# Hand-over from part 1 to part 2: split clearing semaphores, reordered Pool clears and earlier first loads

A Trainium2 kernel in raw Bass, reviewed for correctness before it was run.

## The reference

~~~python
import numpy as np
import jax
import jax.numpy as jnp
def _softmax(x, axis=-1):
    return jax.nn.softmax(x, axis=axis)
def _gelu(x):
    return jax.nn.gelu(x, approximate=True)
def _silu(x):
    return jax.nn.silu(x)
def _sigmoid(x):
    return jax.nn.sigmoid(x)
def _layernorm(x, axis=-1, eps=1e-05):
    m = jnp.mean(x, axis=axis, keepdims=True)
    v = jnp.var(x, axis=axis, keepdims=True)
    return (x - m) / jnp.sqrt(v + eps)
def _scatter_add(tgt, idx, src, axis=0):
    return tgt.at[idx].add(src)
def _segment_sum(src, seg, n):
    return jax.ops.segment_sum(src, seg, n)
kernel_name = 'mk_sandwich_d1_jaxref_r4_e6cff5'
def setup_inputs(seed: int=0):
    np.random.seed(seed)
    _w = jnp.asarray
    def _L0_attn_setup():
        import math
        import jax, jax.numpy as jnp
        import numpy as np
        A = 256
        H = 16
        HS = A // H
        M = 64
        ITERS = 6
        def split_heads(t):
            B, L, _ = t.shape
            return t.reshape(B, L, H, HS).transpose(0, 2, 1, 3)
        def moore_penrose_pinv(x, num_iter):
            abs_x = jnp.abs(x)
            col = abs_x.sum(axis=-1).max(axis=-1)
            row = abs_x.sum(axis=-2).max(axis=-1)
            z = jnp.swapaxes(x, -1, -2) / (col * row)[..., None, None]
            I = jnp.eye(x.shape[-1], dtype=x.dtype)
            for _ in range(num_iter):
                xz = x @ z
                z = 0.25 * z @ (13.0 * I - xz @ (15.0 * I - xz @ (7.0 * I - xz)))
            return z
        key = jax.random.key(seed)
        ks = jax.random.split(key, 6)
        x = jax.random.normal(ks[0], (4, 1024, A), dtype=jnp.float32)
        s = 1.0 / math.sqrt(A)
        Wk = jax.random.normal(ks[1], (A, A), dtype=jnp.float32) * s
        Wq = jax.random.normal(ks[2], (A, A), dtype=jnp.float32) * s
        Wv = jax.random.normal(ks[3], (A, A), dtype=jnp.float32) * s
        Wo = jax.random.normal(ks[4], (A, A), dtype=jnp.float32) * s
        bo = jnp.zeros((A,), dtype=jnp.float32)
        return {'x': x, 'Wk': Wk, 'Wq': Wq, 'Wv': Wv, 'Wo': Wo, 'bo': bo}
    _L0_attn_in = _L0_attn_setup()
    def _L0_ffn_setup():
        import jax, jax.numpy as jnp
        import numpy as np
        DIM = 256
        def _reference_tuple_inner(x, W_r, W_k, W_v, mu_r, mu_k):
            B, T, C = x.shape
            x_prev = jnp.concatenate([jnp.zeros((B, 1, C), x.dtype), x[:, :-1, :]], axis=1)
            xr = mu_r * x + (1.0 - mu_r) * x_prev
            xk = mu_k * x + (1.0 - mu_k) * x_prev
            r = jax.nn.sigmoid(jnp.einsum('btc,dc->btd', xr, W_r))
            k = jnp.einsum('btc,dc->btd', xk, W_k)
            k_act = jnp.square(jax.nn.relu(k))
            out = r * jnp.einsum('btc,dc->btd', k_act, W_v)
            new_state = x[:, -1, :]
            return (out, new_state)
        key = jax.random.key(seed)
        ks = jax.random.split(key, 6)
        B, T, C = (8, 512, DIM)
        x = jax.random.normal(ks[0], (B, T, C), dtype=jnp.float32)
        s = 1.0 / np.sqrt(C)
        W_r = jax.random.uniform(ks[1], (C, C), jnp.float32, -s, s)
        W_k = jax.random.uniform(ks[2], (C, C), jnp.float32, -s, s)
        W_v = jax.random.uniform(ks[3], (C, C), jnp.float32, -s, s)
        mu_r = jax.random.uniform(ks[4], (C,), jnp.float32)
        mu_k = jax.random.uniform(ks[5], (C,), jnp.float32)
        return {'x': x, 'W_r': W_r, 'W_k': W_k, 'W_v': W_v, 'mu_r': mu_r, 'mu_k': mu_k}
    _L0_ffn_in = _L0_ffn_setup()
    _d = {'L0_attn_x': _L0_attn_in['x'], 'L0_attn_Wk': _L0_attn_in['Wk'], 'L0_attn_Wq': _L0_attn_in['Wq'], 'L0_attn_Wv': _L0_attn_in['Wv'], 'L0_attn_Wo': _L0_attn_in['Wo'], 'L0_attn_bo': _L0_attn_in['bo'], 'L0_ffn_W_r': _L0_ffn_in['W_r'], 'L0_ffn_W_k': _L0_ffn_in['W_k'], 'L0_ffn_W_v': _L0_ffn_in['W_v'], 'L0_ffn_mu_r': _L0_ffn_in['mu_r'], 'L0_ffn_mu_k': _L0_ffn_in['mu_k']}
    _x0 = _d['L0_attn_x']
    _d['L0_attn_x'] = jax.random.normal(jax.random.fold_in(jax.random.key(seed), 1), (8, 2048, 256), dtype=_x0.dtype)
    del _x0
    return _d
def reference(L0_attn_x, L0_attn_Wk, L0_attn_Wq, L0_attn_Wv, L0_attn_Wo, L0_attn_bo, L0_ffn_W_r, L0_ffn_W_k, L0_ffn_W_v, L0_ffn_mu_r, L0_ffn_mu_k):
    def _L0_attn_ref(x, Wk, Wq, Wv, Wo, bo):
        import math
        import jax, jax.numpy as jnp
        import numpy as np
        A = 256
        H = 16
        HS = A // H
        M = 64
        ITERS = 6
        def split_heads(t):
            B, L, _ = t.shape
            return t.reshape(B, L, H, HS).transpose(0, 2, 1, 3)
        def moore_penrose_pinv(x, num_iter):
            abs_x = jnp.abs(x)
            col = abs_x.sum(axis=-1).max(axis=-1)
            row = abs_x.sum(axis=-2).max(axis=-1)
            z = jnp.swapaxes(x, -1, -2) / (col * row)[..., None, None]
            I = jnp.eye(x.shape[-1], dtype=x.dtype)
            for _ in range(num_iter):
                xz = x @ z
                z = 0.25 * z @ (13.0 * I - xz @ (15.0 * I - xz @ (7.0 * I - xz)))
            return z
        B, L, _ = x.shape
        k = split_heads(x @ Wk)
        q = split_heads(x @ Wq)
        v = split_heads(x @ Wv)
        q = q / math.sqrt(HS)
        denom = L // M
        q_l = q.reshape(B, H, M, denom, HS).sum(axis=-2) / denom
        k_l = k.reshape(B, H, M, denom, HS).sum(axis=-2) / denom
        s1 = jax.nn.softmax(jnp.einsum('bhld,bhmd->bhlm', q, k_l), axis=-1)
        s2 = jax.nn.softmax(jnp.einsum('bhmd,bhnd->bhmn', q_l, k_l), axis=-1)
        s3 = jax.nn.softmax(jnp.einsum('bhmd,bhld->bhml', q_l, k), axis=-1)
        z_star = moore_penrose_pinv(s2, ITERS)
        out = s1 @ (z_star @ (s3 @ v))
        out = out.transpose(0, 2, 1, 3).reshape(B, L, A)
        return out @ Wo + bo
    def _L0_ffn_ref(x, W_r, W_k, W_v, mu_r, mu_k):
        import jax, jax.numpy as jnp
        import numpy as np
        DIM = 256
        def _reference_tuple_inner(x, W_r, W_k, W_v, mu_r, mu_k):
            B, T, C = x.shape
            x_prev = jnp.concatenate([jnp.zeros((B, 1, C), x.dtype), x[:, :-1, :]], axis=1)
            xr = mu_r * x + (1.0 - mu_r) * x_prev
            xk = mu_k * x + (1.0 - mu_k) * x_prev
            r = jax.nn.sigmoid(jnp.einsum('btc,dc->btd', xr, W_r))
            k = jnp.einsum('btc,dc->btd', xk, W_k)
            k_act = jnp.square(jax.nn.relu(k))
            out = r * jnp.einsum('btc,dc->btd', k_act, W_v)
            new_state = x[:, -1, :]
            return (out, new_state)
        return _reference_tuple_inner(x, W_r, W_k, W_v, mu_r, mu_k)[0]
    x = L0_attn_x
    x = x + _layernorm(_L0_attn_ref(_layernorm(x, axis=-1), L0_attn_Wk, L0_attn_Wq, L0_attn_Wv, L0_attn_Wo, L0_attn_bo), axis=-1)
    x = x + _layernorm(_L0_ffn_ref(_layernorm(x, axis=-1), L0_ffn_W_r, L0_ffn_W_k, L0_ffn_W_v, L0_ffn_mu_r, L0_ffn_mu_k), axis=-1)
    return x
_drawn_inputs = setup_inputs
def setup_inputs(seed=0):
    import zlib
    import numpy as np
    out = dict(_drawn_inputs(seed))
    spreads = {'L0_attn_bo': (0.0, 0.1)}
    factors = {}
    for name, (base, spread) in spreads.items():
        noise = np.random.default_rng([zlib.crc32(name.encode()), seed]).standard_normal(out[name].shape)
        drawn = base * np.exp(spread * noise) if base else spread * noise
        out[name] = jnp.asarray(drawn.astype(out[name].dtype))
    for name, factor in factors.items():
        out[name] = (out[name] * factor).astype(out[name].dtype)
    return out
~~~

## The kernel before

This version passed the check below.

Parts that the change does not touch are left out, as marked.

~~~python
from contextlib import ExitStack
import concourse.bass as bass
from concourse import mybir
F32 = mybir.dt.float32
F16 = mybir.dt.float16
ALU = mybir.AluOpType
ACT = mybir.ActivationFunctionType
AX = mybir.AxisListType
P = 128
HALF = P // 2
def sandwich(nc, x, Wk, Wq, Wv, Wo, bo, W_r, W_k, W_v, mu_r, mu_k, out):
    B, L, A = x.shape
    H, HS, M, ITERS = 16, 16, 64, 6
    KB = A // P
    HB = H // KB
    PAIRS, PB = H // 2, H // 2 // KB
    CH = 512
    NC, NT = L // CH, CH // P
    DEN = L // M
    TM = P // DEN
    EPS = 1e-5
    QSCALE = HS ** -0.5
    assert HS * HB == P and M == HALF and NC == 4 and NT == 4
    ctx = ExitStack()
    with ctx:
        def sb(name, shape, dt=F32, c=ctx):
            return c.enter_context(nc.sbuf_tensor(name, shape, dt))
        def sem(name):
            return ctx.enter_context(nc.semaphore(name))
        bank = [ctx.enter_context(nc.psum_tensor(f"bank{i}", [P, 512], F32)) for i in range(2)]
        wide = [ctx.enter_context(nc.psum_tensor(f"wide{i}", [P, 1024], F32)) for i in range(2)]
        acc = [ctx.enter_context(nc.psum_tensor(f"acc{i}", [P, 512], F32)) for i in range(2)]
        lm_dram = nc.dram_tensor("landmarks", [B, P, 4 * KB * M], F16).ap()
        zt_dram = nc.dram_tensor("inverse", [B, P, PAIRS * M], F32).ap()
# ... lines 35 to 45 left out
        WS = 16.0
# ... lines 47 to 60 left out
        NCONST = 15
        NW = 7 + 1 + 2
        part1 = ctx.enter_context(ExitStack())
        GR = 4
        ROWS = range(GR)
        NTL = NC * NT
# ... lines 67 to 84 left out
        X = [sb(f"X{s}", [P, PAIRS, M], c=part1) for s in ROWS]
        XT = [sb(f"XT{s}", [P, PAIRS, M], c=part1) for s in ROWS]
# ... lines 87 to 94 left out
        XS, ZS, SS = 64.0, 16.0, 16.0
# ... lines 96 to 120 left out
        STATS = ([("st", 0), ("st", 1)] + [k for s in range(2, GR) for k in (("pw", s - 2), ("st", s))]
# ... lines 122 to 177 left out
        class Norm:
# ... lines 179 to 189 left out
            def stats(self, dve, src, g, c):
# ... lines 191 to 194 left out
                dve.wait_ge(self.stats_made, g + 1)
                if not (isinstance(g, int) and g < self.copies):
                    dve.wait_ge(self.applied, g + 1 - self.copies)
                hold(dve)
# ... lines 199 to 203 left out
                act.wait_ge(self.mv_made, g + 1)
                nc.scalar.activation(self.ln[:, :], self.mv[c % self.copies][:, :, 1], ACT.Ln,
                                     bias=EPS).then_inc(self.ln_made, 1)
                act.wait_ge(self.ln_made, g + 1)
                nc.scalar.activation(self.rstd[c % self.copies][:, :], self.ln[:, :], ACT.Exp,
                                     scale=-0.5).then_inc(self.rstd_made, 1)
            def apply(self, dve, dst, src, g, c):
                dve.wait_ge(self.rstd_made, g + 1)
                k = c % self.copies
                for t in range(NT):
                    ins = nc.vector.tensor_scalar(dst[:, t, :], src[:, t, :], self.mv[k][:, t, 0:1],
                                                  self.rstd[k][:, t:t + 1], ALU.subtract, ALU.mult)
                ins.then_inc(self.applied, 1)
        norm_x = Norm("norm_x", 2)
        norm_y = Norm("norm_y")
        norm_m = Norm("norm_m")
        norm_f = Norm("norm_f")
        setup2 = sem("setup2")
        x_in = [sem(f"x_in{i}") for i in range(2)]
        xhat_read = sem("xhat_read")
        bank_full = [sem(f"bank{i}_full") for i in range(2)]
        bank_drained = [sem(f"bank{i}_drained") for i in range(2)]
        wide_full = [sem(f"wide{i}_full") for i in range(2)]
        wide_drained = [sem(f"wide{i}_drained") for i in range(2)]
        acc_full = [sem(f"acc{i}_full") for i in range(2)]
        acc_drained = [sem(f"acc{i}_drained") for i in range(2)]
        x_hi = sem("x_hi")
        q_hi = sem("q_hi")
        k_hi = sem("k_hi")
        m3_max = sem("m3_max")
        q_bd_in = sem("q_bd_in")
        kA_bd_in = sem("kA_bd_in")
        kE_bd_in = sem("kE_bd_in")
        k_stack_in = sem("k_stack_in")
        q_stack_in = sem("q_stack_in")
        NKS = 3 * 4
        zt_in = sem("zt_in")
# ... lines 241 to 257 left out
        NEXT = ("X", "XA", "R", "A", "B1", "B2", "C1", "C2", "M", "F")
        PRO = [("X", 0), ("X", 1), ("XA", 0), ("R", 0), ("XA", 1), ("A", 0), ("X", 2), ("B1", 0), ("R", 1),
# ... lines 260 to 263 left out
        BODY = [("W", 0), ("D", 0), ("E", 0), ("V", 0), ("X", 0), ("H", 0), ("D", 1), ("O", 0), ("XA", 0),
# ... lines 265 to 274 left out
        LAST = [k for k in BODY if k[0] not in NEXT]
        USES = {"X": (0, 0, 0), "R": (1, 0, 0), "A": (2, 0, 1), "B1": (0, 1, 0), "B2": (0, 1, 0),
# ... lines 277 to 297 left out
        def part2_program(eng, stage):
# ... lines 299 to 302 left out
            with eng.Fori(0, B - 1) as b:
                base = [p + b * n for p, n in zip(pro_n, body_n)]
                at, _ = uses(BODY, base)
                for key in BODY:
                    if key[0] in stage:
                        stage[key[0]](at, b + 1 if key[0] in NEXT else b, key[1])
            base = [p + (B - 1) * n for p, n in zip(pro_n, body_n)]
            at, _ = uses(LAST, base)
# ... lines 311 to 314 left out
        def _(sp):
# ... lines 316 to 320 left out
            for w, src in enumerate([mu_r, mu_k]):
                sp.dma_start(mu[:, w, :], src.rearrange("(k p) -> p k", p=P),
                             allow_slow_non_contiguous=True).then_inc(weights_in, 16)
            with sp.Fori(0, B // GR) as i:
                for s in ROWS:
                    n = i * GR + s
                    sp.wait_ge(p_pooled, i * GR + max(s + 1 - NX1, 0))
                    hold(sp)
                    sp.dma_start(x1in[s % NX1][:, :, :], x[bass.ds(n, 1)].rearrange("a (t p) n -> p (a t) n", p=P))\
                        .then_inc(p_in[s], 16)
                for s in ROWS:
                    n = i * GR + s
                    sp.wait_ge(p_dve, of(dve_steps, i, "lmlo", s))
                    hold(sp)
                    sp.dma_start(lm_dram[bass.ds(n, 1)].rearrange("a p n -> p (a n)"),
                                 lm16[s][:, :, :, :].rearrange("p a k m -> p (a k m)")).then_inc(lm_out, 16)
            sp.wait_ge(lm_out, 16 * B)
            sp.wait_ge(zt_out, 16 * B)
            sp.wait_ge(p_pe, len(pe_steps) * B // GR)
            sp.wait_ge(setup2, 8)
            def load_q(b):
                load_bd(q_bd, False, 0, b, q_bd_in)
                src = lm_dram[bass.ds(b, 1)].rearrange("a p (t w k m) -> p (a t) w k m", t=2, w=2, k=KB)
                for slot, t in enumerate((0, 1, 0)):
                    for h in range(HB):
                        q, j = h // 2, h % 2
                        r = slice(32 * slot + HS * j, 32 * slot + HS * (j + 1))
                        sp.dma_start(q_stack[r, q::PB, j * M:(j + 1) * M],
                                     src[h * HS:(h + 1) * HS, t, 0, :, :]).then_inc(q_stack_in, 16)
            def load_bd(dst, lo, key, b, done):
                n = 2 if lo else 1
                src = lm_dram[bass.ds(b, 1)].rearrange("a p (t w k m) -> p (a t) w k m", t=2, w=2, k=KB)
                for h in range(HB):
                    r = slice(h * HS, (h + 1) * HS)
                    for t in range(n):
                        sp.dma_start(dst[r, t, :, h, :], src[r, t, key, :, :]).then_inc(done, 16)
            def load_x(b, c):
                if not (isinstance(b, int) and c < 2):
                    sp.wait_ge(norm_x.applied, b * NC + c - 1)
                    hold(sp)
                src = x[bass.ds(b, 1), c * CH:(c + 1) * CH, :].rearrange("a (t p) n -> p (a t) n", p=P)
                sp.dma_start(xin[c % 2][:, :, :], src).then_inc(x_in[c % 2], 16)
            def stage_X(at, b, c):
                if c == 0:
                    if not isinstance(b, int):
                        sp.wait_ge(m3_max, b)
                        hold(sp)
                    load_bd(kA_bd, False, 1, b, kA_bd_in)
                    if isinstance(b, int):
                        load_q(b)
                if isinstance(b, int):
                    load_x(b, c)
            def stage_XA(at, b, c):
                if not isinstance(b, int) and c < 2:
                    load_x(b, c + 2)
            def stage_B1(at, b, c):
                for k in range(KB):
                    sp.wait_ge(acc_drained[k], at["A", c].acc + 1)
                hold(sp)
                for slot, src in enumerate((kh, kh, kl)):
                    for q in range(PB):
                        sp.dma_start(k_stack[32 * slot:32 * slot + 32, q::PB, c * CH:(c + 1) * CH],
                                     src[32 * q:32 * q + 32, :, :]).then_inc(k_stack_in, 16)
            def stage_F(at, b, c):
                if c:
                    return
                if not isinstance(b, int):
                    sp.wait_ge(k_bd_free, b)
                    sp.wait_ge(zt_free, b)
                    hold(sp)
                load_bd(kE_bd, True, 1, b, kE_bd_in)
                sp.dma_start(zt[:, :, :].rearrange("p a m -> p (a m)"),
                             zt_dram[bass.ds(b, 1)].rearrange("a p n -> p (a n)")).then_inc(zt_in, 16)
            def stage_W(at, b, c):
                if not isinstance(b, int):
                    load_x(b + 1, 0)
                    load_x(b + 1, 1)
                    sp.wait_ge(q_bd_free, b + 1)
                    hold(sp)
                    load_q(b + 1)
            def stage_E(at, b, c):
                sp.wait_ge(xm_made, b * NC + c)
                hold(sp)
                src = x[bass.ds(b, 1), c * CH:(c + 1) * CH, :].rearrange("a (t p) n -> p (a t) n", p=P)
                sp.dma_start(xres[:, :, :], src).then_inc(res_in[c % 2], 16)
            def stage_GA(at, b, c):
                sp.wait_ge(fin_made, b * NC + c + 1)
                hold(sp)
                dst = out[bass.ds(b, 1), c * CH:(c + 1) * CH, :].rearrange("a (t p) n -> p (a t) n", p=P)
# ... lines 410 to 415 left out
        def _(pool):
# ... lines 417 to 422 left out
            g.memset(neg_sel[:, :, :], 0.0).then_inc(const_made, 1)
            pool.wait_ge(const_made, 6)
            g.affine_select(out=ident[:, :], in_=ident[:, :], compare_op=ALU.not_equal, fill=1.0, base=0,
                            pattern=[[-1, P]], channel_multiplier=1).then_inc(const_made, 1)
            o = M - TM
            g.affine_select(out=pool_w[:, :], in_=pool_w[:, :], compare_op=ALU.is_ge, fill=0.0, base=DEN * o,
                            pattern=[[-DEN, 2 * M - TM]], channel_multiplier=1).then_inc(const_made, 1)
            pool.wait_ge(const_made, 8)
            g.affine_select(out=pool_w[:, :], in_=pool_w[:, :], compare_op=ALU.is_ge, fill=0.0,
                            base=DEN - 1 - DEN * o, pattern=[[DEN, 2 * M - TM]],
                            channel_multiplier=-1).then_inc(const_made, 1)
            g.affine_select(out=head_mask[:, :], in_=head_mask[:, :], compare_op=ALU.is_ge, fill=0.0, base=0,
                            pattern=[[-HS, HB]], channel_multiplier=1).then_inc(const_made, 1)
            pool.wait_ge(const_made, 10)
            g.affine_select(out=head_mask[:, :], in_=head_mask[:, :], compare_op=ALU.is_ge, fill=0.0,
                            base=HS - 1, pattern=[[HS, HB]], channel_multiplier=-1).then_inc(const_made, 1)
            op = ones_pair[:, :].rearrange("p (h d) -> p h d", h=2)
            g.affine_select(out=op, in_=op, compare_op=ALU.is_ge, fill=0.0, base=0,
                            pattern=[[-M, 2], [0, HS]], channel_multiplier=1).then_inc(const_made, 1)
            pool.wait_ge(const_made, 12)
            g.affine_select(out=op, in_=op, compare_op=ALU.is_ge, fill=0.0, base=M - 1,
                            pattern=[[M, 2], [0, HS]], channel_multiplier=-1).then_inc(const_made, 1)
            ns = neg_sel[:, :, :].rearrange("k p (j m) -> k p j m", j=2)
            g.affine_select(out=ns, in_=ns, compare_op=ALU.not_equal, fill=-1.0, base=0,
                            pattern=[[-2, PAIRS], [-1, 2], [0, M]], channel_multiplier=1).then_inc(const_made, 1)
            pool.wait_ge(const_made, 7)
            g.tensor_tensor(eye[:, :], ident[:, 0:M], ident[:, M:P], ALU.add).then_inc(const_made, 1)
            for s in ROWS:
                for t in (XT_bd, ST_bd, ZT_bd):
                    g.memset(t[s][:, :, :, :], 0.0).then_inc(p_zero, 1)
            pool.wait_ge(p_pe, len(pe_steps) * B // GR)
            pool.wait_ge(p_dve, len(dve_steps) * B // GR)
            pool.wait_ge(lm_out, 16 * B)
            pool.wait_ge(zt_out, 16 * B)
            g.memset(q_bd[:, :, :, :, :], 0.0).then_inc(setup2, 1)
            g.memset(kA_bd[:, :, :, :, :], 0.0).then_inc(setup2, 1)
            g.memset(kE_bd[:, :, :, :, :], 0.0).then_inc(setup2, 1)
            g.memset(wbd[:, :, :, :], 0.0).then_inc(setup2, 1)
            g.memset(q_stack[:, :, :], 0.0).then_inc(setup2, 1)
            pool.wait_ge(setup2, 5)
            g.memset(k_stack[3 * 32:P, :, :], 0.0).then_inc(setup2, 1)
            pool.wait_ge(setup2, 6)
            g.memset(k_stack[3 * 32:3 * 32 + 1, :, :], 1.0).then_inc(setup2, 1)
            pool.wait_ge(setup2, 7)
            g.memset(m1T[:, :], 0.0).then_inc(setup2, 1)
            def stage_OA(at, b, c):
                n = b * NC + c
                pool.wait_ge(res_in[c % 2], 16 * (b * 2 + c // 2 + 1))
                pool.wait_ge(norm_y.applied, n + 1)
                pool.wait_ge(fin_made, b * NC + max(c - 2, 0))
                g.tensor_tensor(xm[c % 3][:, :, :], yy[:, :, :], xres[:, :, :],
                                ALU.add).then_inc(xm_made, 1)
            def stage_T(at, b, c):
                u, n = at["T", c].bank, b * NC + c
                pool.wait_ge(xk_made, n)
                pool.wait_ge(carry, n + 1)
                for k in range(KB):
                    pool.wait_ge(bank_drained[k], u + 1)
                g.tensor_tensor(xkT[:, :, :], x2T[:, :, 1:CH + 1], x2T[:, :, 0:CH],
                                ALU.subtract).then_inc(dx_made, 1)
            def stage_GA(at, b, c):
                pool.wait_ge(norm_f.applied, b * NC + c + 1)
                g.tensor_tensor(ob[c % 2][:, :, :], ob[c % 2][:, :, :], xm[c % 3][:, :, :],
                                ALU.add).then_inc(fin_made, 1)
            part2_program(pool, {"OA": stage_OA, "T": stage_T, "GA": stage_GA})
        @block.scalar
        def _(act):
# ... lines 490 to 496 left out
            for w, src in enumerate((wq, wk, wv)):
                sc.activation(w16[:, w, 0, :, :], src[:, :, :], ACT.Copy, scale=WS).then_inc(w16_hi, 1)
            with act.Fori(0, B // GR) as i:
                for s in ROWS:
                    act.wait_ge(p_dve, of(dve_steps, i, "mv", s))
                    sc.activation(ln1[s][:, :], mv1[s][:, :, 1], ACT.Ln, bias=EPS).then_inc(p_act, 1)
                    act.wait_ge(p_act, of(act_steps, i, "ln", s))
                    sc.activation(rstd1[s][:, :], ln1[s][:, :], ACT.Exp, scale=-0.5).then_inc(p_act, 1)
                for s in ROWS:
                    act.wait_ge(p_pe, of(pe_steps, i, "lT", s))
                    sc.activation(xlT[s][:, :, :], pb[s][1][:, 0:KB * M].rearrange("p (k m) -> p k m", k=KB),
                                  ACT.Copy).then_inc(p_act, 1)
                for s in ROWS:
                    act.wait_ge(p_pe, of(pe_steps, i, "qk", s))
                    qk = pb[s][0][:, 0:2 * KB * M].rearrange("p (a k m) -> p a k m", a=2, k=KB)
                    sc.activation(qlT[s][:, 0, :, :], qk[:, 0, :, :], ACT.Copy, scale=QSCALE).then_inc(p_act, 1)
                    sc.activation(qlT[s][:, 1, :, :], qk[:, 1, :, :], ACT.Copy).then_inc(p_act, 1)
                    act.wait_ge(p_act, of(act_steps, i, "kl", s))
                    act.wait_ge(lm_out, 16 * GR * i)
                    sc.activation(lm16[s][:, 0:2, :, :], qlT[s][:, :, :, :], ACT.Copy).then_inc(p_act, 1)
                for s in ROWS:
                    act.wait_ge(p_dve, of(dve_steps, i, "shift", s))
                    sc.activation(X[s][:, :, :], X[s][:, :, :], ACT.Exp).then_inc(p_act, 1)
                for s in ROWS:
                    act.wait_ge(p_pe, of(pe_steps, i, "XT", s))
                    sc.activation(XT[s][:, :, :], pm(pb[s][0]), ACT.Copy).then_inc(p_act, 1)
                    act.wait_ge(p_act, of(act_steps, i, "XT", s))
                    sc.activation(ST_d[s][:, :, 0, :], XT[s][:, :, :], ACT.Copy, scale=XS).then_inc(p_act, 1)
                for s in ROWS:
                    act.wait_ge(p_dve, of(dve_steps, i, "gXT", s))
                    sc.activation(Z_d[s][:, :, 0, :], XT[s][:, :, :], ACT.Copy, scale=ZS).then_inc(p_act, 1)
                    sc.activation(ZT_d[s][:, :, 0, :], X[s][:, :, :], ACT.Copy, scale=ZS).then_inc(p_act, 1)
                def high(name, it, s, dst, src, scale):
                    act.wait_ge(p_pe, of(pe_steps, i, name, it, s))
                    sc.activation(dst[s][:, :, 0, :], pm(src), ACT.Copy, scale=scale).then_inc(p_act, 1)
                for it in range(ITERS):
                    for s in ROWS:
                        high("S", it, s, ST_d, pb[s][0], SS / (XS * ZS))
                    if it < ITERS - 1:
                        for s in ROWS:
                            if it == 0:
                                act.wait_ge(p_dve, of(dve_steps, i, "ZTlo", s))
                            else:
                                act.wait_ge(p_dve, of(dve_steps, i, "ZTlo", it - 1, s))
                            act.wait_ge(p_zero, 3 * GR)
                            for j in range(2):
                                r = slice(j * HALF, (j + 1) * HALF)
                                ins = sc.activation(ZT_bd[s][r, :, :, j * M:(j + 1) * M], ZT_d[s][r, :, :, :], ACT.Copy)
                            ins.then_inc(p_act, 1)
                    for s in ROWS:
                        high("T2", it, s, ST_d, pb[s][1], -1.0 / SS)
# ... lines 548 to 553 left out
                for s in ROWS:
                    n = i * GR + s
                    act.wait_ge(p_dve, of(dve_steps, i, "ZTlo", ITERS - 1, s))
                    hold(act)
                    act.dma_start(zt_dram[bass.ds(n, 1)].rearrange("a p n -> p (a n)"),
                                  X[s][:, :, :].rearrange("p a m -> p (a m)")).then_inc(zt_out, 16)
            act.wait_ge(p_pe, len(pe_steps) * B // GR)
            act.wait_ge(p_dve, len(dve_steps) * B // GR)
            act.wait_ge(lm_out, 16 * B)
            act.wait_ge(zt_out, 16 * B)
            def stage_X(at, b, c):
                if not (isinstance(b, int) and c < 2):
                    act.wait_ge(norm_x.applied, b * NC + c - 1)
                norm_x.root(act, b * NC + c, c)
# ... lines 568 to 587 left out
            def stage_F(at, b, c):
                u = at["F", 0].wide
                for t in range(c * NT, (c + 1) * NT):
                    act.wait_ge(wide_full[t % 2], u + t // 2 + 1)
                    if t >= 2:
                        act.wait_ge(e3_read, b * (NC * NT - 1) + t - 1)
                    sc.activation(e3[t % 2][:, :], wide[t % 2][:, :], ACT.Exp).then_inc(wide_drained[t % 2], 1)
            def stage_W(at, b, c):
                a = at["W", 0].acc
                act.wait_ge(acc_full[0], a + 1)
                sc.activation(uT[:, :], acc[0][:, 0:KB * P], ACT.Copy).then_inc(acc_drained[0], 1)
                act.wait_ge(acc_full[1], a + 1)
                sc.activation(rs3[:, :], acc[1][:, 0:256], ACT.Copy).then_inc(acc_drained[1], 1)
            def stage_V(at, b, c):
                u = at["V", 0].bank
                for j in range(2):
                    r = slice(j * HALF, (j + 1) * HALF)
                    act.wait_ge(bank_full[j], u + 1)
                    act.wait_ge(setup2, 8)
                    sc.activation(wbd[r, :, j, :], bank[j][r, 0:PAIRS * HS].rearrange("p (a d) -> p a d", a=PAIRS),
                                  ACT.Copy).then_inc(bank_drained[j], 1)
            def stage_D(at, b, c):
                u = at["D", c]
                for j in range(2):
                    act.wait_ge(bank_full[j], u.bank + 1)
                    sc.activation(m1T[0:H, j * 256:(j + 1) * 256], bank[j][0:H, 0:256],
                                  ACT.Copy).then_inc(bank_drained[j], 1)
            def stage_E(at, b, c):
                u = at["E", c]
                for j in range(PAIRS // 2):
                    act.wait_ge(wide_full[j % 2], u.wide + j // 2 + 1)
                    sc.activation(p1[:, 2 * j:2 * j + 2, :], wide[j % 2][:, :].rearrange("p (a n) -> p a n", a=2),
                                  ACT.Exp).then_inc(wide_drained[j % 2], 1)
            def stage_H(at, b, c):
                u, n = at["H", c].bank, b * NC + c
                for k in range(KB):
                    act.wait_ge(bank_full[k], u + 1)
# ... lines 625 to 668 left out
        def _(dve):
# ... lines 670 to 683 left out
            with dve.Fori(0, B // GR) as i:
                def done(*k):
                    dve.wait_ge(p_dve, of(dve_steps, i, *k))
                for name, s in STATS:
                    if name == "pw":
                        dve.wait_ge(p_act, of(act_steps, i, "rstd", s))
                        if s >= 2:
                            dve.wait_ge(p_pooled, i * GR + s - 1)
                        v.tensor_tensor(pw[s % 2][:, :].rearrange("p (t c) -> p t c", t=NTL)[:, :, 0:TM],
                                        pool_w[:, M - TM:M].unsqueeze(1).to_broadcast([P, NTL, TM]),
# ... lines 694 to 705 left out
                for s in ROWS:
                    dve.wait_ge(p_pooled, i * GR + s + 1)
                    v.bn_stats(stl[s][:, :], pb[s][0][0:M, 0:A]).then_inc(p_dve, 1)
                    done("stl", s)
# ... lines 710 to 714 left out
                for s in ROWS:
                    dve.wait_ge(p_act, of(act_steps, i, "lm", s))
                    v.tensor_tensor(lm16[s][:, 2:4, :, :], qlT[s][:, :, :, :], lm16[s][:, 0:2, :, :],
                                    ALU.subtract).then_inc(p_dve, 1)
# ... lines 719 to 725 left out
                for s in ROWS:
                    dve.wait_ge(p_pe, of(pe_steps, i, "logits", s))
                    dve.wait_ge(zt_out, 16 * GR * i)
                    v.tensor_reduce(mx[s][:, :], pm(pb[s][1]), AX.X, ALU.max).then_inc(p_dve, 1)
                    done("max", s)
                    v.tensor_tensor(X[s][:, :, :], pm(pb[s][1]), mx[s][:, :].unsqueeze(2).to_broadcast(full),
                                    ALU.subtract).then_inc(p_dve, 1)
                for s in ROWS:
                    dve.wait_ge(p_act, of(act_steps, i, "exp", s))
                    v.tensor_reduce(rsum1[s][:, :], X[s][:, :, :], AX.X, ALU.add).then_inc(p_dve, 1)
                    done("sum", s)
# ... lines 737 to 742 left out
                def low(hi_key, dst, src, scale):
                    dve.wait_ge(p_act, of(act_steps, i, *hi_key))
                    v.scalar_tensor_tensor(out=dst[:, :, 1, :], in0=src, scalar=scale, in1=dst[:, :, 0, :],
                                           op0=ALU.mult, op1=ALU.subtract).then_inc(p_dve, 1)
                def blocks(lo_key, dst, src):
                    dve.wait_ge(p_zero, 3 * GR)
                    done(*lo_key)
                    for j in range(2):
# ... lines 751 to 753 left out
                for s in ROWS:
                    dve.wait_ge(p_act, of(act_steps, i, "XT", s))
                    v.tensor_reduce(rc1[s][:, 1, :], XT[s][:, :, :], AX.X, ALU.add).then_inc(p_dve, 1)
                    low(("XThi", s), ST_d[s], XT[s][:, :, :], XS)
# ... lines 758 to 779 left out
                for it in range(ITERS):
# ... lines 781 to 788 left out
                    for s in ROWS:
                        if it < ITERS - 1:
                            low(("Z", it, s), Z_d[s], pm(pb[s][1]), 0.25 / SS)
                            low(("ZT", it, s), ZT_d[s], pm(pb[s][0]), 0.25 / SS)
                        else:
                            dve.wait_ge(p_pe, of(pe_steps, i, "ZT", it, s))
                            v.tensor_scalar(X[s][:, :, :], pm(pb[s][0]), 0.25 / (SS * ZS), None,
                                            ALU.mult).then_inc(p_dve, 1)
            dve.wait_ge(p_act, len(act_steps) * B // GR)
            dve.wait_ge(p_pe, len(pe_steps) * B // GR)
            dve.wait_ge(lm_out, 16 * B)
            dve.wait_ge(zt_out, 16 * B)
# ... lines 801 to 803 left out
            def stage_XA(at, b, c):
                if not (isinstance(b, int) and c < 2):
                    dve.wait_ge(xhat_read, b * NC + c - 1)
                norm_x.apply(dve, xhat[c % 2], xin[c % 2], b * NC + c, c)
# ... lines 808 to 821 left out
                    v.scalar_tensor_tensor(out=kl[:, k, :], in0=acc[k][:, :], scalar=1.0 / WS, in1=kh[:, k, :],
                                           op0=ALU.mult, op1=ALU.subtract).then_inc(acc_drained[k], 1)
            def row_maxima(at, b, c, half):
                u = at[f"B{half + 1}", c]
                for j in (2 * half, 2 * half + 1):
                    dve.wait_ge(wide_full[j % 2], u.wide + 1)
                    v.tensor_reduce(m3[:, 2 * j:2 * j + 2, c], wide[j % 2][:, :].rearrange("p (a n) -> p a n", a=2),
                                    AX.X, ALU.max).then_inc(wide_drained[j % 2], 1)
            def token_maxima(at, b, c, half):
                u = at[f"C{half + 1}", c]
                for t in (2 * half, 2 * half + 1):
                    dve.wait_ge(wide_full[t % 2], u.wide + 1)
                    v.tensor_reduce(m1[:, c * NT + t, :], wide[t % 2][:, :].rearrange("p (h m) -> p h m", h=H),
                                    AX.X, ALU.max).then_inc(wide_drained[t % 2], 1)
            def stage_M(at, b, c):
                u = at["M", 0]
                dve.wait_ge(wide_drained[1], u.wide)
                v.tensor_reduce(m3m[:, :], m3[:, :, :], AX.X, ALU.max).then_inc(m3_max, 1)
                dve.wait_ge(setup2, 8)
                for k in range(KB):
                    dve.wait_ge(bank_full[k], u.bank + 1)
                    v.tensor_scalar(q_stack[3 * 32:P, k * PB:(k + 1) * PB, :],
                                    bank[k][3 * 32:P, :].rearrange("p (a n) -> p a n", a=PB), -1.0, None,
                                    ALU.mult).then_inc(bank_drained[k], 1)
            def stage_W(at, b, c):
                u = at["W", 0].bank
                dve.wait_ge(bank_full[1], u + 1)
                v.reciprocal(rr3[:, :], bank[1][:, 0:PAIRS]).then_inc(bank_drained[1], 1)
                dve.wait_ge(bank_full[0], u + 1)
                dve.wait_ge(bank_drained[1], u + 1)
                for j in range(2):
                    r = slice(j * HALF, (j + 1) * HALF)
                    ins = v.tensor_tensor(un[r, :, :],
                                          bank[0][r, 0:KB * P].rearrange("p (a h d) -> p a h d", h=2, d=HS)[:, :, j, :],
                                          rr3[r, :].unsqueeze(2).to_broadcast([HALF, PAIRS, HS]), ALU.mult)
                ins.then_inc(bank_drained[0], 1)
            def stage_H(at, b, c):
# ... lines 859 to 920 left out
        def _(pe):
# ... lines 922 to 949 left out
            with pe.Fori(0, B // GR) as i:
                for s in ROWS:
                    pe.wait_ge(p_dve, of(dve_steps, i, "pw", s))
                    for t in range(NTL):
                        ins = mm(pb[s][0][0:M, 0:A], pw[s % 2][:, t * M:(t + 1) * M], x1in[s % NX1][:, t, :],
                                 start=(t == 0), stop=(t == NTL - 1))
                    ins.then_inc(p_pooled, 1)
                for s in ROWS:
                    pe.wait_ge(p_dve, of(dve_steps, i, "xl", s))
                    hold(pe)
                    for k in range(KB):
                        ins = tr(pb[s][1][:, k * M:(k + 1) * M], xl[s][:, k * P:(k + 1) * P], ident[0:M, 0:M])
                    ins.then_inc(p_pe, 1)
                for s in ROWS:
                    pe.wait_ge(p_act, of(act_steps, i, "xlT", s))
                    for a, w in enumerate((wq, wk)):
                        for o in range(KB):
# ... lines 967 to 970 left out
                for s in ROWS:
                    pe.wait_ge(p_dve, of(dve_steps, i, "qbd", s))
                    for a in range(PAIRS):
                        k, j = a // PB, a % PB
# ... lines 975 to 978 left out
                for s in ROWS:
                    pe.wait_ge(p_dve, of(dve_steps, i, "X", s))
                    hold(pe)
                    heads(pb[s][0], X[s], lambda r, a: ident[r, r]).then_inc(p_pe, 1)
                for s in ROWS:
                    pe.wait_ge(p_dve, of(dve_steps, i, "cs", s))
                    for a in range(2):
                        ins = tr(pb[s][1][0:PAIRS, a * P:(a + 1) * P], rc1[s][:, a, :], ident[:, :])
                    ins.then_inc(p_pe, 1)
                for s in ROWS:
                    pe.wait_ge(p_dve, of(dve_steps, i, "gb", s))
                    mm(pb[s][1][:, 0:PAIRS], gb[s][:, :, :].rearrange("p h m -> p (h m)"), ident[0:PAIRS, 0:PAIRS],
                       start=True, stop=True).then_inc(p_pe, 1)
                for it in range(ITERS):
                    for s in ROWS:
                        key = ("ZTlo", s) if it == 0 else ("ZTlo", it - 1, s)
                        pe.wait_ge(p_dve, of(dve_steps, i, *key))
                        product(pb[s][0], XT_bd[s], Z_d[s]).then_inc(p_pe, 1)
                    for s in ROWS:
                        pe.wait_ge(p_dve, of(dve_steps, i, "Sbd", it, s))
                        product(pb[s][1], ST_bd[s], ST_d[s],
                                [(lambda a: ident16[:, :], eye15[:, :]),
                                 (lambda a: ST_bd[s][:, a, 0, :], eye7[:, :]),
                                 (lambda a: ST_bd[s][:, a, 1, :], eye7[:, :])]).then_inc(p_pe, 1)
                    for s in ROWS:
                        pe.wait_ge(p_dve, of(dve_steps, i, "T2lo", it, s))
                        product(pb[s][0], ST_bd[s], ST_d[s],
                                [(lambda a: ident16[:, :], eye13[:, :])]).then_inc(p_pe, 1)
                    for s in ROWS:
                        pe.wait_ge(p_dve, of(dve_steps, i, "T3bd", it, s))
                        if it < ITERS - 1:
                            pe.wait_ge(p_act, of(act_steps, i, "ZTbd", it, s))
                            product(pb[s][1], ZT_bd[s], ST_d[s]).then_inc(p_pe, 1)
                        product(pb[s][0], ST_bd[s], ZT_d[s]).then_inc(p_pe, 1)
            pe.wait_ge(p_act, len(act_steps) * B // GR)
            pe.wait_ge(p_dve, len(dve_steps) * B // GR)
            pe.wait_ge(w16_lo, 3)
            TERMS = [(k, wt, xt) for k in range(KB) for wt, xt in ((0, 0), (0, 1), (1, 0))]
# ... lines 1017 to 1087 left out
            def stage_F(at, b, c):
                u = at["F", 0]
                NTL = NC * NT
                def sums(t):
# ... lines 1092 to 1101 left out
                    for a in range(PAIRS):
                        k, q = a // PB, a % PB
                        ins = mm(acc[0][32 * q:32 * q + 32, k * P:(k + 1) * P], vv[:, t, 32 * a:32 * a + 32],
                                 e3[t % 2][:, a * P:(a + 1) * P], start=(first and k == 0), stop=last,
                                 skip_group_check=True)
                    ins.then_inc(acc_full[0] if last else e3_read, 1)
                if c == 0:
                    for k in range(KB):
# ... lines 1110 to 1257 left out
_INS = ["L0_attn_x", "L0_attn_Wk", "L0_attn_Wq", "L0_attn_Wv", "L0_attn_Wo", "L0_attn_bo", "L0_ffn_W_r",
        "L0_ffn_W_k", "L0_ffn_W_v", "L0_ffn_mu_r", "L0_ffn_mu_k"]
def kernel(**inputs):
# ... lines 1261 to 1265 left out
    for name in _INS:
        a = np.ascontiguousarray(inputs[name])
        arrays[f"in_{name}"] = a
        args.append(nc.dram_tensor(f"in_{name}", a.shape, mybir.dt.from_np(a.dtype), kind="ExternalInput").ap())
    shape = inputs["L0_attn_x"].shape
    args.append(nc.dram_tensor("out", shape, F32, kind="ExternalOutput").ap())
# ... lines 1272 to 1274 left out
~~~

## The change

The change shortens the gap between the landmark and inverse phase and the attention phase. The sync engine no longer waits for all eight Pool clears. It waits for part 1 to end on every engine, starts the first x load at once, and waits for a clear only before the DMA that fills the cleared buffer. `bd_cleared` guards `kA_bd` and `q_bd`, `stack_cleared` guards `q_stack`, and `setup2` now counts five steps for the remaining buffers. Pool clears `kA_bd`, `q_bd`, `q_stack` and `kE_bd` first, in the order in which SP fills them in the prologue.

~~~diff
--- before.py
+++ after.py
@@ -218,8 +218,10 @@
         norm_y = Norm("norm_y")
         norm_m = Norm("norm_m")
         norm_f = Norm("norm_f")
         setup2 = sem("setup2")
+        bd_cleared = sem("bd_cleared")
+        stack_cleared = sem("stack_cleared")
         x_in = [sem(f"x_in{i}") for i in range(2)]
         xhat_read = sem("xhat_read")
         bank_full = [sem(f"bank{i}_full") for i in range(2)]
         bank_drained = [sem(f"bank{i}_drained") for i in range(2)]
@@ -336,11 +338,14 @@
                                  lm16[s][:, :, :, :].rearrange("p a k m -> p (a k m)")).then_inc(lm_out, 16)
             sp.wait_ge(lm_out, 16 * B)
             sp.wait_ge(zt_out, 16 * B)
             sp.wait_ge(p_pe, len(pe_steps) * B // GR)
-            sp.wait_ge(setup2, 8)
+            sp.wait_ge(p_dve, len(dve_steps) * B // GR)
+            sp.wait_ge(p_act, len(act_steps) * B // GR)
             def load_q(b):
                 load_bd(q_bd, False, 0, b, q_bd_in)
+                if isinstance(b, int):
+                    sp.wait_ge(stack_cleared, 1)
                 src = lm_dram[bass.ds(b, 1)].rearrange("a p (t w k m) -> p (a t) w k m", t=2, w=2, k=KB)
                 for slot, t in enumerate((0, 1, 0)):
                     for h in range(HB):
                         q, j = h // 2, h % 2
@@ -364,12 +369,16 @@
                 if c == 0:
                     if not isinstance(b, int):
                         sp.wait_ge(m3_max, b)
                         hold(sp)
+                    else:
+                        load_x(b, c)
+                        sp.wait_ge(bd_cleared, 2)
                     load_bd(kA_bd, False, 1, b, kA_bd_in)
                     if isinstance(b, int):
+                        load_x(b, 1)
                         load_q(b)
-                if isinstance(b, int):
+                elif isinstance(b, int) and c >= 2:
                     load_x(b, c)
             def stage_XA(at, b, c):
                 if not isinstance(b, int) and c < 2:
                     load_x(b, c + 2)
@@ -387,8 +396,10 @@
                 if not isinstance(b, int):
                     sp.wait_ge(k_bd_free, b)
                     sp.wait_ge(zt_free, b)
                     hold(sp)
+                else:
+                    sp.wait_ge(setup2, 3)
                 load_bd(kE_bd, True, 1, b, kE_bd_in)
                 sp.dma_start(zt[:, :, :].rearrange("p a m -> p (a m)"),
                              zt_dram[bass.ds(b, 1)].rearrange("a p n -> p (a n)")).then_inc(zt_in, 16)
             def stage_W(at, b, c):
@@ -453,19 +464,18 @@
             pool.wait_ge(p_pe, len(pe_steps) * B // GR)
             pool.wait_ge(p_dve, len(dve_steps) * B // GR)
             pool.wait_ge(lm_out, 16 * B)
             pool.wait_ge(zt_out, 16 * B)
-            g.memset(q_bd[:, :, :, :, :], 0.0).then_inc(setup2, 1)
-            g.memset(kA_bd[:, :, :, :, :], 0.0).then_inc(setup2, 1)
+            g.memset(kA_bd[:, :, :, :, :], 0.0).then_inc(bd_cleared, 1)
+            g.memset(q_bd[:, :, :, :, :], 0.0).then_inc(bd_cleared, 1)
+            g.memset(q_stack[:, :, :], 0.0).then_inc(stack_cleared, 1)
             g.memset(kE_bd[:, :, :, :, :], 0.0).then_inc(setup2, 1)
             g.memset(wbd[:, :, :, :], 0.0).then_inc(setup2, 1)
-            g.memset(q_stack[:, :, :], 0.0).then_inc(setup2, 1)
-            pool.wait_ge(setup2, 5)
+            g.memset(m1T[:, :], 0.0).then_inc(setup2, 1)
+            pool.wait_ge(setup2, 3)
             g.memset(k_stack[3 * 32:P, :, :], 0.0).then_inc(setup2, 1)
-            pool.wait_ge(setup2, 6)
+            pool.wait_ge(setup2, 4)
             g.memset(k_stack[3 * 32:3 * 32 + 1, :, :], 1.0).then_inc(setup2, 1)
-            pool.wait_ge(setup2, 7)
-            g.memset(m1T[:, :], 0.0).then_inc(setup2, 1)
             def stage_OA(at, b, c):
                 n = b * NC + c
                 pool.wait_ge(res_in[c % 2], 16 * (b * 2 + c // 2 + 1))
                 pool.wait_ge(norm_y.applied, n + 1)
@@ -602,9 +612,9 @@
                 u = at["V", 0].bank
                 for j in range(2):
                     r = slice(j * HALF, (j + 1) * HALF)
                     act.wait_ge(bank_full[j], u + 1)
-                    act.wait_ge(setup2, 8)
+                    act.wait_ge(setup2, 5)
                     sc.activation(wbd[r, :, j, :], bank[j][r, 0:PAIRS * HS].rearrange("p (a d) -> p a d", a=PAIRS),
                                   ACT.Copy).then_inc(bank_drained[j], 1)
             def stage_D(at, b, c):
                 u = at["D", c]
@@ -836,9 +846,10 @@
             def stage_M(at, b, c):
                 u = at["M", 0]
                 dve.wait_ge(wide_drained[1], u.wide)
                 v.tensor_reduce(m3m[:, :], m3[:, :, :], AX.X, ALU.max).then_inc(m3_max, 1)
-                dve.wait_ge(setup2, 8)
+                dve.wait_ge(setup2, 5)
+                dve.wait_ge(stack_cleared, 1)
                 for k in range(KB):
                     dve.wait_ge(bank_full[k], u.bank + 1)
                     v.tensor_scalar(q_stack[3 * 32:P, k * PB:(k + 1) * PB, :],
                                     bank[k][3 * 32:P, :].rearrange("p (a n) -> p a n", a=PB), -1.0, None,
~~~

## The check

The check is the build for the chip, then a run in the instruction-level simulator with its race detector on. The run must end, and the outputs must be finite and agree with the reference within bounds. The ways it can end:

A. it passes
B. a data race: two accesses to the same memory (SBUF, PSUM or DRAM) that nothing orders, a PSUM bank conflict among them
C. a semaphore race: a wait that different increments can meet, or an increment or clear that is not ordered with a wait and can change what the wait sees
D. deadlock or hang: instructions wait on each other for ever, whether the build finds the cycle, the simulator stops, or the run times out
E. NaN or inf turns up in an output or on the way
F. wrong values: finite, but they differ from the reference by more than the check allows
G. a read of memory that was never written or still holds another tile's data, or an access out of bounds
H. the build refuses the kernel: no space, an operand or instruction that the hardware rules do not allow, or a check of the builder such as low-precision accumulation
I. the chip stops the program with an error

## The review, before the run

**Part 1 memory reused by early loads.** This is the main risk. `load_x(0, 0)` now runs before any Pool clear, into `xin`, which may lie on released part 1 space.
- Pool waits for final `p_pe`, final `p_dve`, `lm_out` and `zt_out` before its clears. The old SP inherited these through `setup2 >= 8`.
- SP now waits for all four directly, plus `sp.wait_ge(p_act, len(act_steps) * B // GR)`. That is a superset.
- Pool's own part 1 writes, the `p_zero` memsets, are behind `dve.wait_ge(p_zero, 3 * GR)` and so behind final `p_dve`. The constants that DVE and PE consume should be covered the same way.

**Counts.**
- `bd_cleared`: two increments (`kA_bd`, `q_bd`), one wait for 2.
- `stack_cleared`: one increment, waits for 1 on SP and DVE.
- `setup2`: `kE_bd`, `wbd` and `m1T` make 3. Pool waits for 3, then `k_stack[96:128]` makes 4. Pool waits for 4, then row 96 makes 5.
- No fourth increment can precede the third, so SP's wait for 3 in `stage_F` names exactly the first three clears.
- The waits for 8 that are shown, on SP, ACT and DVE, are all replaced. A wait for 8 in an unshown line would hang, since the total is 5.

**Each cleared buffer.**
- `kA_bd`, `q_bd`: memset, `bd_cleared >= 2`, DMA, then `kA_bd_in` or `q_bd_in`. Ordered.
- `q_stack`: Pool clears all rows. SP fills rows 0–95 after `sp.wait_ge(stack_cleared, 1)`. DVE writes rows 96–127 in `stage_M` after its own wait.
- `kE_bd`: SP waits `setup2 >= 3` in the only trip where `b` is an int, the prologue. `F` is in `NEXT`, so `LAST` drops it.
- `wbd`: ACT waits for 5 in `stage_V`.
- `k_stack`: the B1 DMAs touch rows 0–95 and Pool's memsets touch 96–127. The two are now unordered but disjoint by partition. PE reads the tail in F. It must already follow DVE's `bank_drained` from M to see the negated maxima, and M waits for `setup2 >= 5`.
- `m1T`: ACT `stage_D` has no clear wait and runs before V in `BODY`. It needs `bank_full` from PE's D. D should need the banks drained by DVE `stage_W`, which follows `stage_M` in DVE order, and M waited for 5. `m1T` is the third increment, so it is covered.

**SP order and trips.**
- With `b = 0`, X0 issues `load_x(0,0)`, `kA_bd`, `load_x(0,1)`, `q_bd`, then `q_stack`. X1 issues nothing. X2 and X3 still load through the `elif ... c >= 2` branch behind `norm_x.applied`.
- Each chunk is loaded once, so the `x_in` counts are unchanged.
- In the loop `b + 1` is not an int. The new branches vanish, and `stage_W` and `stage_XA` supply chunks 0–3 as before.

**Deadlock.** Pool reaches every clear after waits on part 1 only and its own increments. No clear depends on a part 2 DMA, so SP's new waits close no cycle.

**`hold`.** The new waits that precede DMAs have no `hold(sp)`. They are static, int-only waits, and the old static `setup2 >= 8` also ran straight into a DMA without one.

**Values, shapes, space.** No operand, dtype or shape changes. The memset ranges are the old ones, and there are two extra semaphores.

**Least trust.** `m1T` and the tail of `k_stack`. Their order against ACT and PE once came through every SP load; now it runs through DVE `stage_M`. Unshown uses of `setup2` come second.

Chances: A 87%, B 5%, C 1%, D 4%, E 0.5%, F 1%, G 0.5%, H 0.5%, I 0.5%.

Forecast: A

## The result

The version passed the check. It also gave the right result on a Trainium2 chip.

## An earlier try

An earlier version of this change failed with a data race:

~~~text
RaceCondition: Serialization hazard (Pool instruction with Q7 core 6 writing SBUF partitions 96-111 then Pool instruction with Q7 core 0 writing SBUF partitions 96-111): the earlier instruction is Pool instruction #38 and engine Pool is only synchronized with Pool instructions through #32 when the current instruction issues; two Q7 cores both reading, or both writing, the same 16 SBUF partitions at the same time can corrupt data and hang the Pool engine (seen on trn2 hardware). Make the Pool engine wait for the earlier instruction's completion before it issues the current one.
Earlier instruction:
I-708 :  PL Memset out=[dt.float16@m1T_set:[[512, 128], [1, 512]]] mode=Const constant=0  update:S[setup2]++1
Current instruction:
I-709 :  PL Memset out=[dt.float16@k_stack_set+1572864:[[16384, 32], [1, 16384]]] mode=Const constant=0  update:S[setup2]++1
~~~

From that version to this one:

~~~diff
--- before.py
+++ after.py
@@ -465,18 +465,19 @@
             pool.wait_ge(p_dve, len(dve_steps) * B // GR)
             pool.wait_ge(lm_out, 16 * B)
             pool.wait_ge(zt_out, 16 * B)
             g.memset(kA_bd[:, :, :, :, :], 0.0).then_inc(bd_cleared, 1)
             g.memset(q_bd[:, :, :, :, :], 0.0).then_inc(bd_cleared, 1)
             g.memset(q_stack[:, :, :], 0.0).then_inc(stack_cleared, 1)
             g.memset(kE_bd[:, :, :, :, :], 0.0).then_inc(setup2, 1)
             g.memset(wbd[:, :, :, :], 0.0).then_inc(setup2, 1)
             g.memset(m1T[:, :], 0.0).then_inc(setup2, 1)
+            pool.wait_ge(setup2, 3)
             g.memset(k_stack[3 * 32:P, :, :], 0.0).then_inc(setup2, 1)
             pool.wait_ge(setup2, 4)
             g.memset(k_stack[3 * 32:3 * 32 + 1, :, :], 1.0).then_inc(setup2, 1)
             def stage_OA(at, b, c):
                 n = b * NC + c
                 pool.wait_ge(res_in[c % 2], 16 * (b * 2 + c // 2 + 1))
                 pool.wait_ge(norm_y.applied, n + 1)
                 pool.wait_ge(fin_made, b * NC + max(c - 2, 0))
                 g.tensor_tensor(xm[c % 3][:, :, :], yy[:, :, :], xres[:, :, :],
~~~

## Which parts matter

Each of these was run through the same check:

- the change without its part at lines 340 to 343 (from `sp.wait_ge(setup2, 8)`) of the kernel before: deadlocked ("DeadlockException: Deadlock detected! / simulate(): machine quiescent with 7 timeline(s) still parked — deadlock: /   core 0 I-12224: parked on SemWait { wait: SyncWait { sync_type: semaphore, id: 176, ant_name: Some("res_in0"), wait_mode: sem_ge_reg, wait_value: None, wait_reg: Some("Pool_tmp_720") }, receive_overhead_ns: 8 }")
- the change without its part at lines 457 to 467 (from `g.memset(q_bd[:, :, :, :, :], 0.0).then_inc(setup2, 1)`) of the kernel before: deadlocked ("DeadlockException: Deadlock detected! / simulate(): machine quiescent with 11 timeline(s) still parked — deadlock: /   core 0 I-12227: parked on SemWait { wait: SyncWait { sync_type: semaphore, id: 176, ant_name: Some("res_in0"), wait_mode: sem_ge_reg, wait_value: None, wait_reg: Some("Pool_tmp_723") }, receive_overhead_ns: 8 }")
- the change without its part at lines 606 to 840 (from `act.wait_ge(setup2, 8)`) of the kernel before: deadlocked ("DeadlockException: Deadlock detected! / simulate(): machine quiescent with 7 timeline(s) still parked — deadlock: /   core 0 I-12224: parked on SemWait { wait: SyncWait { sync_type: semaphore, id: 176, ant_name: Some("res_in0"), wait_mode: sem_ge_reg, wait_value: None, wait_reg: Some("Pool_tmp_722") }, receive_overhead_ns: 8 }")

## Why

The change holds because each clear that the old `sp.wait_ge(setup2, 8)` stood for still comes before its consumer, through a wait at that consumer or, for `m1T` and the tail of `k_stack`, through waits on other engines, and because Pool keeps a wait before it clears with a different partition range.

**The wait inside Pool.** The earlier try decides this place. It had the same order of clears but no `pool.wait_ge(setup2, 3)`. It failed between the `m1T` memset, over 128 partitions from 0, and the `k_stack[3 * 32:P, :, :]` memset, over 32 partitions from 96. The tool has Q7 core 6 writing partitions 96-111 in the first and core 0 writing the same partitions in the second. The bytes differ and the engine is the same, but the two cores are not held apart by program order. The Trainium skill's "GPSIMD Engine Reference" says that consecutive Pool instructions are no barrier between cores.

Only `kE_bd`, `wbd` and `m1T` increment `setup2` before that wait, so a value of 3 means that `m1T` is complete. The tool message counts synchronisation along Pool's order ("through #32"), and the pass shows that waiting for `m1T` also covers the earlier full-width clears, including those counted by `bd_cleared` and `stack_cleared`. Moving `m1T` ahead of the `k_stack` memsets is what lets the old `pool.wait_ge(setup2, 7)` go.

**The totals.** The three left-out runs show that producer and consumers must change together.
- With `sp.wait_ge(setup2, 8)` kept, SP stops before any part 2 DMA, since the total is now 5. Pool's first `stage_OA` comes after its clears and waits for `res_in[0]`. SP's `stage_E` would raise that, and it lies after SP's stopped wait.
- With the old Pool clears kept, nothing increments `bd_cleared`. SP stops in its first `stage_X` at `sp.wait_ge(bd_cleared, 2)`, and Pool again parks on `res_in0`.
- With the ACT and DVE waits for 8 kept, DVE's wait in `stage_M` comes before it drains the banks and can never be met. Pool again parks on `res_in0`. How the stop reaches SP before its `stage_E` DMA runs through lines left out. `sp.wait_ge(q_bd_free, b + 1)` in `stage_W` is a candidate.

**Split buffers.** `kA_bd` and `q_bd` are both behind `bd_cleared` at 2. `q_stack` no longer counts in `setup2`, so SP waits `sp.wait_ge(stack_cleared, 1)` before rows 0–95 and DVE waits for it before rows 96–127. `kE_bd` is behind `sp.wait_ge(setup2, 3)`. Dropping one of SP's waits alone would leave a DMA without its own wait for the zeros: not run.

**Early loads.** `load_x(0, 0)` now waits for no clear. The old wait reached SP only after Pool had waited for part 1, including `p_dve`. The new code waits for `p_dve` and `p_act` directly, beside `lm_out`, `zt_out` and `p_pe`. Whether `p_dve` is needed beside `zt_out` was not run: ACT's DMAs into `zt_dram`, which raise `zt_out`, already wait for `of(dve_steps, i, "ZTlo", ITERS - 1, s)`. Whether `xin` overlaps part 1 space is not shown, since its declaration is left out.

**Not settled.** The left-out runs all stop on a count, so none shows which of SP's five waits the order needs. The order of the `m1T` clear before ACT's `stage_D` goes through PE lines left out. The pass says that some order exists, not which. Whether `pool.wait_ge(setup2, 4)` is required was not run.

## On a chip

The result states that this version also gave the right result on a Trainium2 chip, so nothing that the simulator left open spoiled that run. Nothing shown runs the earlier try on a chip; that its hazard matters there rests on the tool's words "seen on trn2 hardware" and, for stale reads across Q7 cores, on the GPSIMD page.

## The review in hindsight

The forecast was right. Two steps decided it: listing the writer, wait and reader of each cleared buffer, and counting `setup2` to 5 with every shown wait for 8 replaced. The left-out runs agree with the counts, since each mixture of old and new totals that was run deadlocked.

There is one real flaw. On Pool's waits the review wrote "Pool waits for 3, then `k_stack[96:128]` makes 4" and used the wait to show that "No fourth increment can precede the third". It never asked why Pool must wait for itself at all. That wait is the line whose absence broke the earlier try.

The code shows the reason: `m1T[:, :]` starts at partition 0 and `k_stack[3 * 32:P, :, :]` at partition 96. The old code also had a Pool wait on each side of the `k_stack` memsets, `setup2` at 5 and at 7.

The review did name "`m1T` and the tail of `k_stack`" as least trusted, which is the right pair of buffers. Its reason was order against ACT and PE, not the two Pool memsets against each other. Had the wait been missing, the review as reasoned would probably have passed the version.

## What to carry to other kernels

When clears on Pool are reordered, compare the partition ranges, start partition included, of each Pool instruction with those of every earlier one that Pool has not yet waited for. When one counting semaphore is split, recount its total and change every consumer's wait together: each mixture of old and new tried here deadlocked. When a late wait is replaced by several early ones, list what the old wait also implied through its producer and carry those conditions over.
